# Quantised multi-head cross-attention, output projection and gated feed-forward block

A Trainium2 kernel in raw Bass, and a series of changes to it. Each change is traced through the code, then its result is given.

During setup, TensorE projects the query rows and group 0 of the keys and values, and VectorE, ScalarE and GpSimd quantise them. Attention then runs over 200 query tiles: each tile gets four score chunks that alternate between `PS[0]` and `PS[1]`, an `Exp` on ScalarE into 8-bit `Pr`, and a value product in `PO`. The 46 key/value units of each later head group are computed on a step plan, from a four-slot ring `CT` that SP fills: the first four of group 1 run before the score chunks, in `PK` and `PO`, and the others between the chunks, through PSUM bank `PK`. The output projection starts during the last head group's tiles and the feed-forward block follows, each over 13 row tiles. Each engine runs its own instruction stream, and explicit semaphore counts order engines, DMAs and reused buffers.

## The inputs

The reference program's inputs, by name, type and shape:

~~~text
x: float32 [16, 100, 512]
ctx_2048: float32 [16, 361, 512]
L0_xattn_Wq: float32 [512, 512]
L0_xattn_bq: float32 [512]
L0_xattn_Wkv: float32 [512, 1024]
L0_xattn_bkv: float32 [1024]
L0_xattn_Wp: float32 [512, 512]
L0_xattn_bp: float32 [512]
L0_ffn_w13: float32 [2816, 512]
L0_ffn_w2: float32 [512, 1408]
L0_ffn_norm_w: float32 [1408]
~~~

## The kernel

This version passes the check below. Parts that the changes do not touch are left out, as marked.

~~~python
from contextlib import ExitStack
import numpy as np
import concourse.bass as bass
from concourse import mybir
F32, BF16, F16 = mybir.dt.float32, mybir.dt.bfloat16, mybir.dt.float16
I8, U8, U16, F32R = mybir.dt.int8, mybir.dt.uint8, mybir.dt.uint16, mybir.dt.float32r
ALU = mybir.AluOpType
ACT = mybir.ActivationFunctionType
X = mybir.AxisListType.X
P = 128
TOK, C, KEYS, H, HD = 1600, 512, 5776, 16, 32
FF = 1408
NK = C // P
NF = FF // P
NT = -(-TOK // P)
LAST = TOK - (NT - 1) * P
FULL = NT - 1
NU = -(-KEYS // P)
ULAST = KEYS - (NU - 1) * P
KP = NU * P
GH = 4
NG = H // GH
GC = GH * HD
PAIRT = 2 * FULL + 1
NA = H // 2 * PAIRT
PHASE = GH // 2 * PAIRT
PARTS = 3
WPARTS = 2
PV_PART = (0, 12, 24, 36, NU)
NPV = len(PV_PART) - 1
VT_LO = (0, 16, 32)
K_CAST, K_SPLIT, K_STORE = 1, 2, 3
LAG = 4
VRING = 4
PAD_SCORE = 1.0e30
CHUNK = 1536
CW = [min(CHUNK, KEYS - c) for c in range(0, KEYS, CHUNK)]
NC_ = len(CW)
ODD_HEAD_AT, EVEN_HEAD_AT = [1, 3, 5, 6, 8], [15, 16, 18, 20, 22]
OUT_AT = 7
NB = 4
BATCH = [list(range(b, min(b + NB, NU))) for b in range(0, NU, NB)]
NBT = len(BATCH)
WSP = 4
WP_AT = (NG - 1) * PHASE - 4
BP_AT = WP_AT + 7
EARLY_W = {0: (NG - 1) * PHASE + 8, 1: NA - PAIRT + 2, 2: NA - PAIRT + 10}
DEEP = 4
FRONT = 4
DONE_CH = (NG - 1) * GC
ROWS_AT = [(NG - 1) * PHASE + 10 + 3 * t for t in range(NT)]
GSPLIT = 640
W2_SPLIT = [(0, 4), (4, 8), (8, NF)]
RING = 4
MAGIC = 12582912.0
Q_AFTER = {b: [b] if b < 9 else [] for b in range(NBT)}
Q_AFTER[NBT - 1] = list(range(9, NT))
Q_HEAD = 9
LN255 = float(np.log(255.0))
EPS = 1e-5
F16_UNIT = float(2.0 ** 24)
QSCALE = float(1.0 / np.sqrt(np.float32(HD)))
def plan_units():
    steps, start = {}, 0
    for g in range(1, NG):
        for u in range(NU):
            steps[g, u] = start + u if g > 1 else -1 if u < NB else u - NB - (u - NB) // 7
        start = steps[g, NU - 1] + 7
    return steps
STEP_OF_UNIT = plan_units()
UNITS = {}
for _unit, _step in STEP_OF_UNIT.items():
    UNITS.setdefault(_step, []).append(_unit)
def tile_of(i):
    p, j = divmod(i, PAIRT)
    if j == 2 * FULL:
        return p, [(2 * p, FULL * P, LAST, 0), (2 * p + 1, FULL * P, LAST, LAST)]
    return p, [(2 * p + j // FULL, (j % FULL) * P, P, 0)]
class Chain:
    def __init__(self, eng, sem):
        self.eng, self.sem, self.n = eng, sem, 0
    def mark(self, ins):
        self.n += 1
        ins.then_inc(self.sem, 1)
    def sync(self):
        self.eng.wait_ge(self.sem, self.n)
    def link(self, ins):
        self.mark(ins)
        self.sync()
def build(nc, x, ctxt, ctxl, Wq, bq, Wkv, bkv, Wp, bp, w13T, w2T, norm_w, eye, Qd, Kd, Od, Rd, out):
    ctx = ExitStack()
    with ctx:
        def sb(name, shape, dt):
            return ctx.enter_context(nc.sbuf_tensor(name, shape, dt))
        def sem(name):
            return ctx.enter_context(nc.semaphore(name))
        ident = sb("ident", [P, P], F32)
        ones = sb("ones", [P, P], BF16)
        BK3 = sb("BK3", [P, C], BF16)
        BV = sb("BV", [P, NG], F32)
        SV = sb("SV", [P, NG], F32)
        VMX = sb("VMX", [P, 2, NBT], F32)
        VS3 = sb("VS3", [P, 2, 3], F32)
        SQN = sb("SQN", [P, NT, H], F32)
        SQP = sb("SQP", [P, H // 2], F32)
        ZB = sb("ZB", [P, NA], F32)
        RZ = sb("RZ", [P, NA], F32)
        MN = sb("MN", [P, 2, NC_], F32)
        MS = sb("MS", [P, 2, 1], F32)
        MJ = sb("MJ", [P, NC_], F32)
# ... lines 111 to 113 left out
        am = sb("am", [P, 3, H], F32)
        kam = sb("kam", [P, 2, 2, NB * GH], F32)
        sc = sb("sc", [P, DEEP, 16], F32)
        stage = ExitStack()
        def tmp(name, shape, dt, scope=stage):
            return scope.enter_context(nc.sbuf_tensor(name, [P] + shape, dt))[:]
        def ring(name, n, shape, dt, scope=stage):
            return [tmp(f"{name}{r}", shape, dt, scope) for r in range(n)]
        CT = ring("CT", RING, [NK, P], F32)
        KB = ring("KB", 2, [NB, GH, HD + 1], F32)
        VV = ring("VV", 2, [NB * P], F32)
        KI = tmp("KI", [NB, GC], I8)
        KD = tmp("KD", [NB, GC], F32)
        KE = tmp("KE", [NB, GC], F32)
        KS = tmp("KS", [NB, GH, P], BF16)
        VV += [tmp(f"VV{b}", [NB * P], F32) for b in range(2, 5)]
        VB = ring("VB", VRING, [NB * P], BF16)
        WG = tmp("WG", [NK, 2, GC], F32)
        VI = [tmp("VI0", [NU, GC], BF16)]
        KT, QT = [None, None], [None, None]
        for r in (1, 0):
            KT[r], QT[r] = tmp(f"KT{r}", [KEYS], BF16), tmp(f"QT{r}", [NT * P], BF16)
        with ExitStack() as early:
            BK = tmp("BK", [C], F32, early)
            BR = tmp("BR", [C], F32, early)
            BH = tmp("BH", [C], BF16, early)
            BM = tmp("BM", [C], BF16, early)
            BL = tmp("BL", [C], BF16, early)
            BQ = tmp("BQ", [C], F32, early)
        S = ring("S", 2, [KP], F32)
        Pr = ring("Pr", 2, [NU // 2, P, 2], U8)
        PP = ring("PP", 2, [NU // 2, P], U16)
        with ExitStack() as early:
            VF = tmp("VF", [KP], F32, early)
        PT = ring("PT", 2, [NU, P], U16)
        VI.append(tmp("VI1", [NU, GC], BF16))
        with ExitStack() as early:
            WQ = tmp("WQ", [NK, C], F32, early)
            XT = ring("XT", 2, [C], F32, early)
            XN = ring("XN", 2, [C], F32, early)
            XNT = ring("XNT", 2, [NK, P], F32, early)
            QF = tmp("QF", [H, HD], F32, early)
            QS = ring("QS", 2, [H, P], BF16, early)
# ... lines 157 to 160 left out
        with ExitStack() as early:
            OL = ring("OL", 2, [DONE_CH], F32, early)
            XR = ring("XR", 2, [C], F32, early)
            XO = ring("XO", 2, [C], F32, early)
            OT = tmp("OT", [NK - 1, P], F32, early)
        BP, BPT = XO[0], XO[1].bitcast(BF16)[:, 0:C]
        BP3 = BK3[:, :]
        XIF = [tmp("XIF0", [NK, P], F32R)]
        XI = [tmp("XI0", [C], BF16)]
        XB = ring("XB", 2, [C], F32)
        Y = tmp("Y", [C], F32)
        X1 = [tmp("X10", [C], F32)]
        XIT = tmp("XIT", [NK, P], BF16)
        OT3 = tmp("OT3", [P], F32)
        tmp("PADA", [16], F32)
        AO = tmp("AO", [NT, 2, 2 * HD], F32)
# ... lines 177 to 179 left out
        WP = tmp("WP", [NK, C], F32, stage)
# ... lines 181 to 185 left out
        IQF = ring("IQF", 2, [NF, P], F32R, stage)
        WN = tmp("WN", [FF], F32, stage)
        G = tmp("G", [FF], F32, stage)
        GW = tmp("GW", [FF], F32, stage)
        IQ = tmp("IQ", [FF], BF16, stage)
        IQT = tmp("IQT", [NF, P], BF16, stage)
        YO = ring("YO", 2, [C], F32, stage)
# ... lines 193 to 195 left out
        TG = tmp("TG", [FF], F32, stage)
        XIF.append(tmp("XIF1", [NK, P], F32R, stage))
        def halves(k):
            low = 0 if k == 2 else 1
            return W13[:, k, 1 - low, :], W13[:, k, low, :], W13F[:, k, low, :]
        PS = [ctx.enter_context(nc.psum_tensor(f"PS{i}", [P, CHUNK], F32)) for i in range(2)]
        PO = ctx.enter_context(nc.psum_tensor("PO", [P, C], F32))
        PK = ctx.enter_context(nc.psum_tensor("PK", [P, C], F32))
# ... lines 204 to 209 left out
        M = {n: sem(n) for n in names}
# ... lines 211 to 218 left out
        def unit_rows(u):
            return ULAST if u == NU - 1 else P
        def unit_bank(g, u):
            if g == 0 or STEP_OF_UNIT[g, u] < 0:
                return (PO if u % 2 else PK)[:, 0:2 * GC]
            half = g * NU + u - first_of_step(g, u)
            return PK[:, half * 2 * GC:(half + 1) * 2 * GC]
        def rows(t):
            return LAST if t == FULL else P
        def first_of_step(g, u):
            a, b = UNITS[STEP_OF_UNIT[g, u]][0]
            return a * NU + b
        def last_of_step(g, u):
            a, b = UNITS[STEP_OF_UNIT[g, u]][-1]
            return a * NU + b
# ... lines 234 to 243 left out
        def _(sp):
            def load_unit(g, u):
                k = g * NU + u
                n = unit_rows(u)
                if k >= RING:
                    sp.wait_ge(M["s_ku"], k - RING + 1)
                sp.dma_start(CT[k % RING][:, :, 0:n], ctxl if u == NU - 1 else ctxt[u]).then_inc(s_ct[k % RING], 16)
            def store_k(g, b):
                kb, us = g * NBT + b, BATCH[b]
                full = len(us) - (us[-1] == NU - 1)
                sp.wait_ge(M["s_kp"], kb + 1)
                sp.wait_ge(M["s_kh"], kb + 1)
                sp.dma_start(Kd[g, us[0] * P:(us[0] + full) * P].rearrange("(n p) h c -> p n (h c)", p=P),
                             KS[:, 0:full].rearrange("p n h c -> p n (h c)")).then_inc(M["s_kd"], 16)
                if full < len(us):
                    sp.dma_start(Kd[g, KEYS - ULAST:KEYS], KS[0:ULAST, full]).then_inc(M["s_kl"], 16)
            def load_wg(g):
                if g:
                    sp.wait_ge(M["s_ku"], g * NU)
                sp.dma_start(WG[:, :, 0, :], wkv_v[:, :, g * GC:(g + 1) * GC]).then_inc(M["s_wg"], 16)
                sp.dma_start(WG[:, :, 1, :], wkv_v[:, :, C + g * GC:C + (g + 1) * GC]).then_inc(M["s_wg1"], 16)
            def turn_v(g, b):
                kb, us = g * NBT + b, BATCH[b]
                sp.wait_ge(M["s_vg"], kb - NBT + 1)
                if b == 0 and g >= 2:
                    sp.wait_ge(M["s_pv"], PHASE * (g - 1))
                sp.dma_start_transpose(VI[g % 2][:, us[0]:us[-1] + 1, :],
                                       VB[kb % VRING][:, 0:len(us) * P]).then_inc(s_vb[kb % VRING], 16)
            def load_x(t):
                s = M[f"s_x{t % 2}"]
# ... lines 274 to 281 left out
            def load_head(h, piece):
                if piece == 0:
                    if h >= 3:
                        sp.wait_ge(M["s_qk"], NC_ * PAIRT * ((h - 3) // 2 + 1))
                    first = Q_HEAD * P if h == 0 else 0
                    sp.dma_start_transpose(QT[h % 3][:, first:].rearrange("p (a n) -> p a n", a=1),
                                           Qd[first:, h, :]).then_inc(s_qt[h % 3], 16)
                    return
                c0, w = (piece - 1) * CHUNK, CW[piece - 1]
                if h % GH == 0:
                    batches = (c0 + w) // (NB * P) if piece < NC_ else NBT
                    sp.wait_ge(M["s_kd"], 16 * (NBT * (h // GH) + batches))
                    if piece == NC_:
                        sp.wait_ge(M["s_kl"], 16 * (h // GH + 1))
                sp.dma_start_transpose(KT[h % 3][:, c0:c0 + w].rearrange("p (a n) -> p a n", a=1),
                                       Kd[h // GH, c0:c0 + w, h % GH, :]).then_inc(s_kt[h % 3], 16)
            def store_q(t):
                sp.wait_ge(M["s_qs"], t + 1)
                sp.dma_start(Qd[t * P:(t + 1) * P], QS[t % 2]).then_inc(M[f"s_qd{t % 2}"], 16)
            load_wg(0)
            load_unit(0, 0)
            sp.dma_start(BK, bkv[0:C].partition_broadcast(P)).then_inc(M["s_bk"], 16)
            sp.dma_start(ident[:, :], eye).then_inc(M["s_bk"], 16)
            load_x(0)
            for u in range(1, RING):
                load_unit(0, u)
            load_x(1)
            sp.dma_start(WQ, Wq.rearrange("(k p) c -> p k c", p=P)).then_inc(M["s_w"], 16)
# ... lines 310 to 314 left out
            for b in range(NBT):
                if b >= 3:
                    store_k(0, b - 3)
                while nxt < min(NU, NB * b + 7):
                    load_unit(0, nxt)
                    nxt += 1
                for t in Q_AFTER[b][:1]:
                    if 3 <= t + 3 < NT:
                        load_x(t + 3)
                if b:
                    for t in Q_AFTER[b - 1]:
                        store_q(t)
                if b in (7, 9):
                    load_head(0, (b - 5) // 2)
            sp.wait_ge(M["s_qd0"], 16 * (-(-Q_HEAD // 2)))
            sp.wait_ge(M["s_qd1"], 16 * (Q_HEAD // 2))
            sp.dma_start_transpose(QT[0][:, 0:Q_HEAD * P].rearrange("p (a n) -> p a n", a=1),
                                   Qd[0:Q_HEAD * P, 0, :]).then_inc(M["s_q0"], 16)
            store_k(0, NBT - 3)
            load_wg(1)
            for u in UNITS[-1]:
                load_unit(*u)
            store_k(0, NBT - 2)
            store_q(Q_HEAD)
            load_head(0, 3)
            store_k(0, NBT - 1)
            store_q(Q_HEAD + 1)
            load_head(0, NC_)
            for t in range(Q_HEAD + 2, NT):
                store_q(t)
            def store_out(p):
                sp.wait_ge(M["s_nrm"], p + 1)
                sp.dma_start(Od[:, 2 * HD * p:2 * HD * (p + 1)].rearrange("(t p) c -> p t c", p=P),
                             AO[:, :, p % 2, :]).then_inc(M[f"s_ao{p % 2}"], 16)
            def load_rows(t):
                if t == 0:
                    sp.wait_ge(M["s_ao0"], 16 * (H // 4 - 1))
                    sp.wait_ge(M["s_ao1"], 16 * (H // 4 - 1))
                if t >= 2:
                    sp.wait_ge(M["r_tp"], t - 1)
                sp.dma_start(OL[t % 2], Od[t * P:(t + 1) * P, 0:DONE_CH]).then_inc(M[f"r_ol{t % 2}"], 16)
            def load_x_rows(t):
                if t >= 2:
                    sp.wait_ge(M["r_pr"], t - 1)
                sp.dma_start(XR[t % 2][0:rows(t), :], x_v[t * P:t * P + rows(t), :]).then_inc(M[f"r_x{t % 2}"], 16)
            def store_rows(t):
                sp.wait_ge(M["r_xo"], t + 1)
                sp.dma_start(Rd[t * P:t * P + rows(t), :], XO[t % 2][0:rows(t), :]).then_inc(M[f"r_st{t % 2}"], 16)
            def load_base(t):
                sp.wait_ge(M[f"r_st{t % 2}"], 16 * (t // 2 + 1))
                sp.wait_ge(*((M["f_x1"], t - 1) if t >= 2 else (M["r_pr"], NT - 1 + (t == 0))))
                sp.dma_start(XB[t % 2][0:rows(t), :], Rd[t * P:t * P + rows(t), :]).then_inc(M[f"f_xb{t % 2}"], 16)
            def load_w13(k, e):
                cols = slice(e * 2 * FF // WSP, (e + 1) * 2 * FF // WSP)
                sp.dma_start(halves(k)[2][:, cols], w13T[k * P:(k + 1) * P, cols]).then_inc(M[f"f_w{k % 2}"], 16)
            for n, lo in enumerate(VT_LO):
                sp.wait_ge(M["s_vt"], n + 1)
                hi = VT_LO[n + 1] if n + 1 < len(VT_LO) else NU
                sp.dma_start_transpose(VI[0][:, lo:hi, :],
                                       VI[1][:, lo:hi, :].rearrange("p u c -> p (u c)")).then_inc(M["s_vi"], 16)
            sp.wait_ge(M["s_qd0"], 16 * (-(-NT // 2)))
            sp.wait_ge(M["s_qd1"], 16 * (NT // 2))
            load_head(0, 0)
            for s in range(3):
                for g, u in UNITS[s]:
                    load_unit(g, u)
            for i in range(NA):
                p, j = divmod(i, PAIRT)
                for g, u in UNITS.get(i + 3, []):
                    if u == 0:
                        load_wg(g)
                    load_unit(g, u)
                for g, b in dve_batches.get(i - K_STORE, []):
                    store_k(g, b)
                if j == OUT_AT and 0 < p < H // 2 - 1:
                    store_out(p - 1)
                if i + 3 in ROWS_AT:
                    load_rows(ROWS_AT.index(i + 3))
# ... lines 393 to 453 left out
        def _(pe):
            def unit(g, u, slices=range(NK)):
                k = g * NU + u
                n = unit_rows(u)
                if 0 in slices:
                    pe.wait_ge(s_ct[k % RING], 16 * (k // RING + 1))
                    if u == 0:
                        pe.wait_ge(M["s_wg"], 16 * (g + 1))
                        pe.wait_ge(M["s_wg1"], 16 * (g + 1))
                    done = first_of_step(g, u) if g and STEP_OF_UNIT[g, u] >= 0 else k - 1
                    if done > 0:
                        pe.wait_ge(M["s_kve"], done)
                bank = unit_bank(g, u)
                for c in slices:
                    for d in range(2 * (c % 2), 2 * (c % 2) + 2):
                        if c < 2:
                            pe.matmul(bank[0:n, 0:GC], CT[k % RING][:, d, 0:n], WG[:, d, 0, :], start=(d == 0), stop=False)
                        else:
                            last = pe.matmul(bank[:, GC:GC + n], WG[:, d, 1, :], CT[k % RING][:, d, 0:n],
                                             start=(d == 0), stop=(d == NK - 1))
                    if c == 1:
                        if k == 0:
                            pe.wait_ge(M["s_b3"], 1)
                        pe.matmul(bank[0:n, 0:GC], ones[:, 0:n], BK3[:, g * GC:(g + 1) * GC], start=False, stop=True)
                if NK - 1 in slices:
                    last.then_inc(M["s_ku"], 1)
            pe.wait_ge(M["cst"], 1)
            def x_transpose(t):
                pe.wait_ge(M["s_xn"], t + 1)
                if t:
                    pe.wait_ge(M["s_tpe"], t)
                for c in range(NK):
                    last = pe.transpose(PS[0][:, c * P:(c + 1) * P], XN[t % 2][:, c * P:(c + 1) * P], ident[:, :])
                last.then_inc(M["s_tp"], 1)
            def query(t):
                pe.wait_ge(M["s_tpe"], t + 1)
                if t == 0:
                    pe.wait_ge(M["s_w"], 16 * 2)
                if t:
                    pe.wait_ge(M["s_qe"], t)
                for c in range(NK):
                    last = pe.matmul(PS[1][:, 0:C], XNT[t % 2][:, c, :], WQ[:, c, :],
                                     start=(c == 0), stop=(c == NK - 1))
                last.then_inc(M["s_q"], 1)
            for b in range(NBT):
                for u in BATCH[b]:
                    unit(0, u)
                if b == 0:
                    pe.wait_ge(M["s_bk"], 16 * 2)
                    x_transpose(0)
                for t in Q_AFTER[b]:
                    query(t)
                    if t + 1 < NT:
                        x_transpose(t + 1)
            for u in UNITS[-1]:
                unit(*u)
            def scores(i, c):
                n = NC_ * i + c
                _, segs = tile_of(i)
                if c == 0:
                    for h, *_r in segs:
                        pe.wait_ge(s_kt[h % 3], 16 * NC_ * (h // 3 + 1))
                        if h == 0 and i < Q_HEAD:
                            pe.wait_ge(M["s_q0"], 16)
                        else:
                            pe.wait_ge(s_qt[h % 3], 16 * (h // 3 + 1))
                if n >= 2:
                    pe.wait_ge(M["s_ev"], n - 1)
                for f in range(0, CW[c], 512):
                    w = min(512, CW[c] - f)
                    for h, q0, r, p0 in segs:
                        last = pe.matmul(PS[n % 2][p0:p0 + r, f:f + w], QT[h % 3][0:PARTS * HD, q0:q0 + r],
                                         KT[h % 3][0:PARTS * HD, c * CHUNK + f:c * CHUNK + f + w],
                                         start=True, stop=True)
                last.then_inc(M["s_qk"], 1)
            def values(i, part):
                _, segs = tile_of(i)
                g = i // PHASE
                h = segs[0][0] % GH
                w = HD * len(segs)
                pe.wait_ge(M["s_un"], NPV * i + part + 1)
                if part == 0:
                    if i % PHASE == 0:
                        for r in range(VRING if g else 0):
                            pe.wait_ge(s_vb[r], 16 * (NBT * g // VRING))
                        pe.wait_ge(M["s_vi"], 16 * len(VT_LO))
                    pe.wait_ge(*((M["s_pve"], i) if i else (M["s_kve"], NU + NB)))
                for u in range(*PV_PART[part:part + 2]):
                    last = pe.matmul(PO[:, 0:w], PT[i % 2][:, u, :].bitcast(F16),
                                     VI[g % 2][:, u, h * HD:h * HD + w], start=(u == 0), stop=(u == NU - 1))
                last.then_inc(M["s_pv"] if part == NPV - 1 else M["s_pvp"], 1)
            def rows_turn(t, k):
                if k == 0:
                    pe.wait_ge(M[f"r_ol{t % 2}"], 16 * (t // 2 + 1))
                    pe.wait_ge(*((M["r_xo"], t) if t else (M["s_kve"], NG * NU)))
                last = pe.transpose(PK[:, k * P:(k + 1) * P], OL[t % 2][:, k * P:(k + 1) * P], ident[:, :])
                if k == NK - 2:
                    last.then_inc(M["r_tp"], 1)
            def rows_product(t, piece):
                n, cols = rows(t), slice(piece // NK * (C // 2), (piece // NK + 1) * (C // 2))
                k = piece % NK
                if piece == 0:
                    pe.wait_ge(M["s_wp"], NK)
                    pe.wait_ge(M["r_ot"], t + 1)
                if k < NK - 1:
                    for half in range(0, P, n):
                        pe.matmul(PK[0:n, cols], OT[:, k, half:half + n], WP[:, k, cols],
                                  start=(k == 0 and half == 0), stop=False)
                    return
                if piece == NK - 1:
                    if t == 0:
                        pe.wait_ge(M["r_b3"], 1)
                    pe.wait_ge(M[f"r_x{t % 2}"], 16 * (t // 2 + 1))
                pe.matmul(PK[0:n, cols], ident[0:n, 0:n], XR[t % 2][0:n, cols], start=False, stop=False)
                last = pe.matmul(PK[0:n, cols], ones[:, 0:n], BP3[:, cols], start=False, stop=True)
                if piece == 2 * NK - 1:
                    last.then_inc(M["r_pr"], 1)
            def front_turn(t):
                if t == 0:
                    pe.wait_ge(M["s_nr0"], 1)
                pe.wait_ge(*((M["f_x1"], t) if t else (M["r_xo"], NT)))
                pe.transpose(PK[:, 0:P], AO[:, t].rearrange("p a c -> p (a c)"), ident[:, :]).then_inc(M["f_tp"], 1)
            for i in range(NA):
                units = UNITS.get(i, [])
                for c in range(NC_):
                    scores(i, c)
                    if i == NA - 1 and c == 0:
# ... lines 581 to 583 left out
                    work = [(unit_, k) for unit_ in units for k in range(NK)]
                    for unit_, k in work[c * len(units):(c + 1) * len(units)]:
                        unit(*unit_, [k])
                    if c < NK - 1 and i in ROWS_AT:
                        rows_turn(ROWS_AT.index(i), c)
# ... lines 589 to 593 left out
            def transposes(t):
                if t == 2:
                    pe.wait_ge(M["s_pve"], NA)
                if t == FRONT:
                    pe.wait_ge(M["s_nrm"], H // 2)
                pe.wait_ge(M["f_tpe"], t)
                pe.transpose(PO[:, 0:P], AO[:, t].rearrange("p a c -> p (a c)"), ident[:, :]).then_inc(M["f_tp"], 1)
            def expand(t, half):
                n = rows(t)
                XF = XIF[t % 2]
                if half == 0:
                    pe.wait_ge(M["f_xif"], t + 1)
                if t:
                    pe.wait_ge(M["f_g" if half else "f_rl"], t)
                cols = range(0, FF, 512)
                for f, c in [(f, c) for c in range(NK) for f in cols] if t == 0 else [(f, c) for f in cols for c in range(NK)]:
                    w = min(512, FF - f)
                    if t == 0 and half == 0 and f == 0:
                        pe.wait_ge(M["f_lo"], c + 1)
                    for a in range(WPARTS):
                        last = pe.matmul(PS[half][0:n, f:f + w], XF[:, c, 0:n],
                                         W13[:, c, a, half * FF + f:half * FF + f + w],
                                         start=(c == 0 and a == 0), stop=(c == NK - 1 and a == WPARTS - 1))
                last.then_inc(M["f_up" if half else "f_up0"], 1)
            def project(t):
                n = rows(t)
# ... lines 620 to 624 left out
                for half in range(0, P, n):
                    last = pe.matmul(PK[0:n, :], OT3[:, half:half + n], WP[:, NK - 1, :], start=(half == 0),
                                     stop=(half + n == P))
                last.then_inc(M["f_pr"], 1)
            def last_values(i):
                for c in range(NPV):
                    values(i, c)
# ... lines 632 to 642 left out
            for s in range(2, NT + 3):
# ... lines 644 to 649 left out
                if 0 <= s - 3:
                    t, n = s - 3, rows(s - 3)
                    pe.wait_ge(M["f_iqf"], t + 1)
                    if t == 0:
                        pe.wait_ge(M["f_lo"], NK + len(W2_SPLIT))
                    if s < NT:
                        pe.wait_ge(M["f_x1"], s + 1)
                    else:
                        pe.wait_ge(M["f_yo"], t)
                    for k in range(NF):
                        for a in range(WPARTS):
                            last = pe.matmul(PK[0:n, :], IQF[t % 2][:, k, 0:n], W2[:, k, a, :],
                                             start=(k == 0 and a == 0), stop=(k == NF - 1 and a == WPARTS - 1))
                    last.then_inc(M["f_dn"], 1)
                if s + 1 < NT:
                    transposes(s + 1)
# ... lines 666 to 668 left out
        def _(act):
            def unit_out(g, u):
                k = g * NU + u
                n = unit_rows(u)
                kb = g * NBT + u // NB
                act.wait_ge(M["s_ku"], last_of_step(g, u) + 1 if g and STEP_OF_UNIT[g, u] >= 0 else k + 1)
                if u % NB == 0:
                    if kb >= 2:
                        act.wait_ge(M["s_kr"], kb - 1)
                    if g >= 2:
                        act.wait_ge(M["s_vg"], (g - 2) * NBT + u // NB + 1)
                if k == 0:
                    act.wait_ge(M["s_bv"], 16 * NG)
                bank = unit_bank(g, u)
                act.activation(KB[kb % 2][0:n, u % NB, :, 0:HD], bank[0:n, 0:GC].rearrange("p (h d) -> p h d", d=HD), ACT.Copy)
                v_to = VV[u // NB][:, u % NB * P:u % NB * P + n] if g else VF[:, u * P:u * P + n]
                act.activation(v_to, bank[:, GC:GC + n], ACT.Identity, bias=BV[:, g:g + 1]).then_inc(M["s_kve"], 1)
            def k_round(g, b):
                kb, n = g * NBT + b, len(BATCH[b])
# ... lines 688 to 694 left out
            def k_high(g, b):
                kb, n = g * NBT + b, len(BATCH[b])
                if kb:
                    act.wait_ge(M["s_kd"], 16 * kb)
                if b == 0 and g:
                    act.wait_ge(M["s_kl"], 16 * g)
                for a, (full, done) in enumerate(((KD, "s_k6"), (KE, "s_k8"))):
                    act.wait_ge(M[done], kb + 1)
                    top = full[:, 0:n, :].bitcast(BF16).rearrange("p n (h d w) -> p n h d w", d=HD, w=2)[:, :, :, :, 1]
                    last = act.activation(KS[:, 0:n, :, a * HD:(a + 1) * HD], top, ACT.Copy)
                last.then_inc(M["s_kh"], 1)
            act.wait_ge(M["cst"], 1)
            def x_sqrt(t):
                act.wait_ge(M["s_sd"], t + 1)
                act.activation(sd[:, t % 2, 0:1], mv[:, t % 2, 1:2], ACT.Sqrt).then_inc(M["s_act"], 1)
            def x_transposed(t):
                act.wait_ge(M["s_tp"], t + 1)
                if t >= 2:
                    act.wait_ge(M["s_q"], t - 1)
                act.activation(XNT[t % 2].rearrange("p a b -> p (a b)"), PS[0][:, 0:C], ACT.Copy).then_inc(M["s_tpe"], 1)
            def value_ints(n):
                lo = VT_LO[n]
                hi = VT_LO[n + 1] if n + 1 < len(VT_LO) else NU
                act.wait_ge(M["s_vr"], 1)
                eight = Pr[0].rearrange("p t q b -> p (t q b)").bitcast(I8)[:, lo * P:hi * P]
                act.activation(eight, VF[:, lo * P:hi * P], ACT.Copy, scale=VS3[:, 0, 2:3]).then_inc(M["s_v8"], 1)
                act.wait_ge(M["s_v8"], n + 1)
                act.activation(VI[1][:, lo:hi, :].rearrange("p u c -> p (u c)"), eight, ACT.Copy).then_inc(M["s_vt"], 1)
            x_sqrt(0)
            x_sqrt(1)
# ... lines 725 to 740 left out
            for t in Q_AFTER[NBT - 1][1:]:
# ... lines 742 to 745 left out
                if t == Q_HEAD + 1:
                    k_high(0, NBT - 1)
            for n in range(len(VT_LO)):
                value_ints(n)
            def values_out(i):
# ... lines 751 to 755 left out
                if j == 0 and p >= 2:
                    act.wait_ge(M[f"s_ao{p % 2}"], 16 * (p // 2))
                if len(segs) == 1:
                    act.activation(AO[:, j % FULL, p % 2, (j // FULL) * HD:(j // FULL + 1) * HD], PO[:, 0:HD],
                                   ACT.Copy).then_inc(M["s_pve"], 1)
                else:
                    act.activation(AO[0:LAST, FULL, p % 2, 0:HD], PO[0:LAST, 0:HD], ACT.Copy)
                    act.activation(AO[LAST:P, FULL, p % 2, HD:2 * HD], PO[LAST:P, HD:2 * HD],
                                   ACT.Copy).then_inc(M["s_pve"], 1)
            def rows_turned(t):
                act.wait_ge(M["r_tp"], t + 1)
                if t:
                    act.wait_ge(M["r_pr"], t)
                act.activation(OT, PK[:, 0:DONE_CH].rearrange("p (a b) -> p a b", b=P), ACT.Copy).then_inc(M["r_ot"], 1)
            def rows_out(t):
                n = rows(t)
                act.wait_ge(M["r_pr"], t + 1)
                if t >= 2:
                    act.wait_ge(M[f"r_st{t % 2}"], 16 * (t // 2))
                act.activation(XO[t % 2][0:n, :], PK[0:n, :], ACT.Copy).then_inc(M["r_xo"], 1)
            for u in UNITS[-1] + UNITS[0]:
                unit_out(*u)
            def transposed(t):
                act.wait_ge(M["f_tp"], t + 1)
                if t:
                    act.wait_ge(M["f_pr"], t)
                act.activation(OT3, (PK if t < 2 else PO)[:, 0:P], ACT.Copy).then_inc(M["f_tpe"], 1)
            def root(t):
                n = rows(t)
                act.wait_ge(M["f_sd1"], t + 1)
                act.activation(sd[0:n, 0, 0:1], mv[0:n, 0, 1:2], ACT.Sqrt).then_inc(M["f_sd1d"], 1)
            for i in range(NA):
                act.wait_ge(M["s_mx"], i + 1)
                if i < 2:
                    act.wait_ge(M["s_pad"], i + 1)
                if i >= 2:
                    act.wait_ge(s_tr[i % 2], 16 * (i // 2))
                act.activation(Pr[i % 2].rearrange("p t q b -> p t b q"),
                               S[i % 2].rearrange("p (t b q) -> p t b q", b=2, q=P), ACT.Exp, bias=MS[:, i % 2, 0:1],
                               scale=-1.0, accum_out=ZB[:, i:i + 1]).then_inc(M["s_exp"], 1)
                for g, b in dve_batches.get(i - K_SPLIT, []):
                    k_high(g, b)
                for g, b in dve_batches.get(i - K_CAST, []):
                    k_round(g, b)
                for u in UNITS.get(i + 1, []):
                    unit_out(*u)
                if i - 1 in ROWS_AT:
                    rows_out(ROWS_AT.index(i - 1))
# ... lines 804 to 809 left out
            def split_w2(n):
                lo, hi = W2_SPLIT[n]
                act.wait_ge(M["f_w2"], 16)
                act.wait_ge(M["f_hi"], NK + n)
                act.activation(W2[:, lo:hi, 0, :], W2F[:, lo:hi], ACT.Copy).then_inc(M["f_hi"], 1)
# ... lines 815 to 840 left out
        def _(v):
            chain = Chain(v, M["s_dve"])
            link = chain.link
            link(v.memset(ones[:, :], 1.0))
            for a in range(2):
                link(v.memset(KB[a], 127.0e-8))
# ... lines 847 to 857 left out
            link(v.tensor_tensor(BL, BR, BM, ALU.subtract))
            link(v.tensor_scalar(BK3[:, :], BH, ident[:, 0:1], None, ALU.mult))
            link(v.scalar_tensor_tensor(BK3[:, :], BM, ident[:, 1:2], BK3[:, :], ALU.mult, ALU.add))
            v.scalar_tensor_tensor(BK3[:, :], BL, ident[:, 2:3], BK3[:, :], ALU.mult, ALU.add).then_inc(M["s_b3"], 1)
            def batch(g, b):
                kb = g * NBT + b
                us = BATCH[b]
                n = len(us)
                w = (n - 1) * P + unit_rows(us[-1])
                K_ = kam[:, kb % 2]
                v.wait_ge(M["s_kve"], g * NU + us[-1] + 1)
                if kb >= 2:
                    v.wait_ge(M["s_k6"], kb - 1)
                chain.mark(v.tensor_reduce(K_[:, 0, 0:n * GH], KB[kb % 2][:, 0:n].rearrange("p n h d -> p (n h) d"),
                                           X, ALU.max, apply_absolute_value=True))
                yield
                vals = VV[b][:, 0:w] if g else VF[:, us[0] * P:us[0] * P + w]
# ... lines 875 to 880 left out
            def v_step(g):
                T = VS3[:, g % 2]
                link(v.tensor_reduce(T[:, 0:1], VMX[:, g % 2, :], X, ALU.max))
                link(v.tensor_scalar(T[:, 1:2], T[:, 0:1], 1.0 / 127.0, 1e-8, ALU.mult, ALU.max))
                link(v.tensor_scalar(SV[:, g:g + 1], T[:, 1:2], F16_UNIT, None, ALU.mult))
                v.reciprocal(T[:, 2:3], T[:, 1:2]).then_inc(M["s_vr"], 1)
                v.wait_ge(M["s_vr"], g + 1)
# ... lines 888 to 898 left out
            def finish(stages):
                for _ in stages:
                    pass
# ... lines 902 to 904 left out
            def query(t):
                j = t % 2
                if t:
                    v.wait_ge(M["s_qs"], t)
                v.wait_ge(M["s_q"], t + 1)
                qf = QF.rearrange("p h d -> p (h d)")
                v.tensor_tensor(qf, PS[1][:, 0:C], BQ, ALU.add).then_inc(M["s_qe"], 1)
                v.wait_ge(M["s_qe"], t + 1)
                link(v.tensor_reduce(am[:, 0, :], QF, X, ALU.max, apply_absolute_value=True))
                link(v.tensor_scalar(am[:, 1, :], am[:, 0, :], 1.0 / 127.0, 1e-8 / QSCALE, ALU.mult, ALU.max))
                v.tensor_scalar(SQN[:, t, :], am[:, 1, :], -QSCALE / 127.0, None, ALU.mult)
                link(v.reciprocal(am[:, 2, :], am[:, 1, :]))
                link(v.tensor_tensor(QF, QF, am[:, 2, :].unsqueeze(2).to_broadcast([P, H, HD]), ALU.mult))
                link(v.tensor_scalar(QF, QF, MAGIC, None, ALU.add))
                if t >= 2:
                    v.wait_ge(M[f"s_qd{j}"], 16 * (t // 2))
                v.tensor_scalar(QS[j][:, :, 0:PARTS * HD].rearrange("p h (a d) -> p h a d", a=PARTS),
                                QF.unsqueeze(2).to_broadcast([P, H, PARTS, HD]), -MAGIC, None,
                                ALU.add).then_inc(M["s_qs"], 1)
# ... lines 924 to 970 left out
            def low_part(k):
                high, low, full = halves(k)
                v.wait_ge(M["f_hi"], k + 1)
                v.wait_ge(M["f_lo"], k)
                v.tensor_tensor(low, full, high.bitcast(F32), ALU.subtract).then_inc(M["f_lo"], 1)
            def split_w2(n):
                lo, hi = W2_SPLIT[n]
                v.wait_ge(M["f_hi"], NK + n + 1)
                v.wait_ge(M["f_lo"], NK + n)
                v.tensor_tensor(W2[:, lo:hi, 1, :], W2F[:, lo:hi], W2[:, lo:hi, 0, :].bitcast(F32),
                                ALU.subtract).then_inc(M["f_lo"], 1)
            def add_residual(t):
                n = rows(t)
                v.wait_ge(M[f"f_xb{t % 2}"], 16 * (t // 2 + 1))
                v.wait_ge(M["f_pr"], t + 1)
                v.tensor_tensor(X1[t % DEEP][0:n, :], PK[0:n, :], XB[t % 2][0:n, :], ALU.add).then_inc(M["f_x1"], 1)
            def token_stats(t):
                n, q = rows(t), t % DEEP
                v.wait_ge(M["f_x1"], t + 1)
                link(v.bn_stats(st[0:n, 0, 0:6], X1[q][0:n, :]))
                link(v.bn_aggr(mv[0:n, 0, :], st[0:n, 0, 0:6]))
                v.tensor_scalar(mv[0:n, 0, 1:2], mv[0:n, 0, 1:2], EPS, None, ALU.add).then_inc(M["f_sd1"], 1)
            def quantise_tokens(t):
                n, q = rows(t), t % DEEP
                S_ = sc[0:n, q, :]
# ... lines 996 to 1015 left out
            def hidden(t):
                n = rows(t)
                S_ = sc[0:n, t % DEEP, :]
# ... lines 1019 to 1073 left out
        def _(gp):
            link = Chain(gp, M["s_pool"]).link
            def k_scale(g, b):
                kb, n = g * NBT + b, len(BATCH[b])
                m = n * GH
                gp.wait_ge(M["s_kr"], kb + 1)
                KA = KB[kb % 2][:, 0:n].rearrange("p n h d -> p (n h) d")[:, :, 0:HD]
                gp.tensor_tensor(KA, KA, kam[:, kb % 2, 1, 0:m].unsqueeze(2).to_broadcast([P, m, HD]),
                                 ALU.mult).then_inc(M["s_kn"], 1)
# ... lines 1083 to 1112 left out
            def scale_wp(k):
                gp.wait_ge(M["f_c"], 16 * NK)
                gp.wait_ge(M["s_vr"], NG)
                gp.tensor_scalar(WP[:, k, :], WP[:, k, :], SV[:, k:k + 1], 1.0, ALU.mult, ALU.mult).then_inc(M["s_wp"], 1)
            def bias_parts(part):
# ... lines 1118 to 1131 left out
                else:
                    gp.tensor_tensor(BP3, BP3, BPT, ALU.add).then_inc(M["r_b3"], 1)
            def normalise(p):
                a = AO[:, :, p % 2, :]
                final = p == H // 2 - 1
                gp.wait_ge(M["s_pve"], PAIRT * (p + 1))
                gp.wait_ge(M["s_rz"], p + 1 + final)
                r = RZ[:, p * PAIRT:(p + 1) * PAIRT]
# ... lines 1140 to 1147 left out
            def normalise_front():
                a = AO[:, :, (H // 2 - 1) % 2, :]
                gp.wait_ge(M["s_pve"], NA - PAIRT + FULL + FRONT)
                gp.wait_ge(M["s_rz"], H // 2)
                gp.wait_ge(M["s_nrm"], H // 2 - 1)
                for m in range(2):
                    w = a[:, 0:FRONT, m * HD:(m + 1) * HD]
                    r = RZ[:, NA - PAIRT + m * FULL:NA - PAIRT + m * FULL + FRONT]
                    last = gp.tensor_tensor(w, w, r.unsqueeze(2).to_broadcast([P, FRONT, HD]), ALU.mult)
                last.then_inc(M["s_nr0"], 1)
            def unpack(i, part):
                t0, t1 = PV_PART[part] // 2, PV_PART[part + 1] // 2
# ... lines 1160 to 1165 left out
            def split_w13(k):
                high, low, full = halves(k)
                gp.wait_ge(M[f"f_w{k % 2}"], 16 * WSP * (k // 2 + 1))
                gp.tensor_scalar(high, full, 1.0, 0.0, ALU.mult, ALU.add).then_inc(M["f_hi"], 1)
                gp.wait_ge(M["f_hi"], k + 1)
                gp.tensor_tensor(low, full, high.bitcast(F32), ALU.subtract).then_inc(M["f_lo"], 1)
# ... lines 1172 to 1216 left out
_INS = ["x", "ctxt", "ctxl", "Wq", "bq", "Wkv", "bkv", "Wp", "bp", "w13T", "w2T", "norm_w", "eye"]
def kernel(x, ctx_2048, L0_xattn_Wq, L0_xattn_bq, L0_xattn_Wkv, L0_xattn_bkv, L0_xattn_Wp, L0_xattn_bp,
# ... lines 1219 to 1233 left out
    args = [nc.dram_tensor(n, arrays[n].shape, F32, kind="ExternalInput").ap() for n in _INS]
    scratch = [
        nc.dram_tensor("q_rows", (NT * P, H, P), BF16, kind="Internal").ap(),
        nc.dram_tensor("k_rows", (NG, KEYS, GH, P), BF16, kind="Internal").ap(),
        nc.dram_tensor("attn_out", (NT * P, C), F32, kind="Internal").ap(),
        nc.dram_tensor("base_rows", (NT * P, C), F32, kind="Internal").ap(),
    ]
    out = nc.dram_tensor("out", (TOK, C), F32, kind="ExternalOutput").ap()
# ... lines 1242 to 1245 left out
~~~

## The check

Each version is built for the chip and then run in the instruction-level simulator with its race detector on. The run must end, and the outputs must be finite and agree with the reference within bounds. A version can fail by a data race (a PSUM bank conflict among them), a semaphore race, a deadlock, NaN or inf, wrong values, a read of memory that it has not written, or a refusal by the build. The simulator fills memory that was never written with NaN and refuses most reads of bytes that still belong to an earlier tile.

## Change 1, to the kernel above

This one passes the check and is taken as given; some later changes start from it.

~~~diff
--- before.py
+++ after.py
@@ -64,7 +64,7 @@
     steps, start = {}, 0
     for g in range(1, NG):
         for u in range(NU):
-            steps[g, u] = start + u if g > 1 else -1 if u < NB else u - NB - (u - NB) // 7
+            steps[g, u] = start + u - (u // 16 if g > 1 else u // 6)
         start = steps[g, NU - 1] + 7
     return steps
 STEP_OF_UNIT = plan_units()
@@ -332,8 +332,9 @@
                                    Qd[0:Q_HEAD * P, 0, :]).then_inc(M["s_q0"], 16)
             store_k(0, NBT - 3)
             load_wg(1)
-            for u in UNITS[-1]:
-                load_unit(*u)
+            for s in range(3):
+                for g, u in UNITS[s]:
+                    load_unit(g, u)
             store_k(0, NBT - 2)
             store_q(Q_HEAD)
             load_head(0, 3)
@@ -375,9 +376,6 @@
             sp.wait_ge(M["s_qd0"], 16 * (-(-NT // 2)))
             sp.wait_ge(M["s_qd1"], 16 * (NT // 2))
             load_head(0, 0)
-            for s in range(3):
-                for g, u in UNITS[s]:
-                    load_unit(g, u)
             for i in range(NA):
                 p, j = divmod(i, PAIRT)
                 for g, u in UNITS.get(i + 3, []):
@@ -505,8 +503,6 @@
                     query(t)
                     if t + 1 < NT:
                         x_transpose(t + 1)
-            for u in UNITS[-1]:
-                unit(*u)
             def scores(i, c):
                 n = NC_ * i + c
                 _, segs = tile_of(i)
@@ -517,6 +513,8 @@
                             pe.wait_ge(M["s_q0"], 16)
                         else:
                             pe.wait_ge(s_qt[h % 3], 16 * (h // 3 + 1))
+                if n == 1:
+                    pe.wait_ge(M["s_qe"], NT)
                 if n >= 2:
                     pe.wait_ge(M["s_ev"], n - 1)
                 for f in range(0, CW[c], 512):
@@ -773,7 +771,7 @@
                 if t >= 2:
                     act.wait_ge(M[f"r_st{t % 2}"], 16 * (t // 2))
                 act.activation(XO[t % 2][0:n, :], PK[0:n, :], ACT.Copy).then_inc(M["r_xo"], 1)
-            for u in UNITS[-1] + UNITS[0]:
+            for u in UNITS[0]:
                 unit_out(*u)
             def transposed(t):
                 act.wait_ge(M["f_tp"], t + 1)
@@ -788,6 +786,8 @@
                 act.wait_ge(M["s_mx"], i + 1)
                 if i < 2:
                     act.wait_ge(M["s_pad"], i + 1)
+                if i == 0:
+                    act.wait_ge(M["s_vt"], len(VT_LO))
                 if i >= 2:
                     act.wait_ge(s_tr[i % 2], 16 * (i // 2))
                 act.activation(Pr[i % 2].rearrange("p t q b -> p t b q"),
~~~

## Change 2, on top of change 1

~~~diff
--- before.py
+++ after.py
@@ -535,7 +535,7 @@
                         for r in range(VRING if g else 0):
                             pe.wait_ge(s_vb[r], 16 * (NBT * g // VRING))
                         pe.wait_ge(M["s_vi"], 16 * len(VT_LO))
-                    pe.wait_ge(*((M["s_pve"], i) if i else (M["s_kve"], NU + NB)))
+                    pe.wait_ge(*((M["s_pve"], i) if i else (M["s_kve"], NU)))
                 for u in range(*PV_PART[part:part + 2]):
                     last = pe.matmul(PO[:, 0:w], PT[i % 2][:, u, :].bitcast(F16),
                                      VI[g % 2][:, u, h * HD:h * HD + w], start=(u == 0), stop=(u == NU - 1))
~~~

The change lowers the `s_kve` count that `values` awaits before its first tile from `NU + NB` to `NU`. Two things are to be checked: whether every unit that `unit_bank` places in `PO` is evicted once `s_kve` reaches `NU`, and whether no group 1 unit uses `PO` under the present step plan.

`unit_bank` returns `PO` only in its first branch, for an odd `u` in group 0 or at a negative step. In group 0 these are units 1, 3, up to 45, and unit 45 is the 46th and last of the group. Each `unit_out` raises `s_kve` by one on its second activation, and ScalarE takes units in order; the Trainium skill's page "PSUM — Partial Sum Buffer" calls that queue strict FIFO. A count of `NU`, 46, therefore includes the eviction of unit 45, and all group 0 reads of `PO` are over.

The plan gives group 1 `u - u // 6`, whose smallest value is 0, and groups 2 and 3 start at 45 and 95. No step is negative, so every later unit gets a slice of `PK`. Counts 47 to 50, which the old threshold also awaited, belong to `(1, 0)` to `(1, 3)` and concern `PK` alone. `unit` itself guards that bank with `first_of_step`. From the second tile on, `values` waits on `s_pve`, so `PO` stays ordered.

Verdict: it passes the check.

Result: the version passed the check.

## Change 3, on top of change 2

~~~diff
--- before.py
+++ after.py
@@ -376,6 +376,9 @@
             sp.wait_ge(M["s_qd0"], 16 * (-(-NT // 2)))
             sp.wait_ge(M["s_qd1"], 16 * (NT // 2))
             load_head(0, 0)
+            for s in range(3):
+                for g, u in UNITS[s]:
+                    load_unit(g, u)
             for i in range(NA):
                 p, j = divmod(i, PAIRT)
                 for g, u in UNITS.get(i + 3, []):
~~~

The change adds, after `load_head(0, 0)`, a loop that loads the units of steps 0 to 2, while the earlier loop stays. Two things are to be checked: whether the counts of `s_ct` still match the thresholds in `unit`, and whether each write into a `CT` slot is ordered against the matmuls that read that slot.

Units `(1, 0)`, `(1, 1)` and `(1, 2)` are `k` 46, 47 and 48, in slots 2, 3 and 0. The first load of `k` 46 is the twelfth into slot 2 and brings `s_ct[2]` to 192, the threshold of that unit. The added load brings it to 208, which is the threshold of `(1, 4)`, `k` 50. The counts run one load ahead, leaving step 4 free to multiply stale rows.

The added load of `(1, 0)` waits for `s_ku` at 46 - 4 + 1 = 43, which says that unit 42 has left slot 2. `unit(1, 0)` reads `CT[2]` through step 0 and raises `s_ku` to 47 only with its last slice. TensorE may start it on the first load's 192. SP's other waits, `s_vt`, `s_qd0` and `s_qd1` among them, concern setup work and follow none of these matmuls. The second write of `CT[2]` is thus unordered against their reads.

This is met first: step 3 needs the load in SP trip 0, behind the duplicates, so step 4 comes later. The overwrite alone repeats the same `ctxt[0]` bytes and would not alter values on a chip.

Verdict: it fails with a data race.

Result: the version failed with a data race.

~~~text
RaceCondition: Single-core race (core 0)
WRITE(CT2) without proper synchronization with prior op READ(CT2) which is PE instruction #533, but this WRITE is only synchronized with PE instructions through #518. The current op is SDMA packets on HWDGE queue of SP (qSPDynamicHW) engines 0,1,2,3,4,5,6,7,8,9,10,11,12,13,14,15 (#110 on engine 0).
Prior Instruction I-2381 :  PE Matmult out=[dt.float32@PK_set+128:[[512, 128], [1, 128]]] in=[dt.float32@CT2_set:[[512, 128], [1, 128]], dt.float32@WG_set+128:[[1024, 128], [1, 128]]] start_tensor_calc=True stop_tensor_calc=False tile_size=(128, 128) tile_position=(0, 0) 
[cut]
~~~

## Change 4, on top of change 2

~~~diff
--- before.py
+++ after.py
@@ -332,9 +332,6 @@
                                    Qd[0:Q_HEAD * P, 0, :]).then_inc(M["s_q0"], 16)
             store_k(0, NBT - 3)
             load_wg(1)
-            for s in range(3):
-                for g, u in UNITS[s]:
-                    load_unit(g, u)
             store_k(0, NBT - 2)
             store_q(Q_HEAD)
             load_head(0, 3)
@@ -376,6 +373,9 @@
             sp.wait_ge(M["s_qd0"], 16 * (-(-NT // 2)))
             sp.wait_ge(M["s_qd1"], 16 * (NT // 2))
             load_head(0, 0)
+            for s in range(3):
+                for g, u in UNITS[s]:
+                    load_unit(g, u)
             for i in range(NA):
                 p, j = divmod(i, PAIRT)
                 for g, u in UNITS.get(i + 3, []):
@@ -513,8 +513,6 @@
                             pe.wait_ge(M["s_q0"], 16)
                         else:
                             pe.wait_ge(s_qt[h % 3], 16 * (h // 3 + 1))
-                if n == 1:
-                    pe.wait_ge(M["s_qe"], NT)
                 if n >= 2:
                     pe.wait_ge(M["s_ev"], n - 1)
                 for f in range(0, CW[c], 512):
@@ -786,8 +784,6 @@
                 act.wait_ge(M["s_mx"], i + 1)
                 if i < 2:
                     act.wait_ge(M["s_pad"], i + 1)
-                if i == 0:
-                    act.wait_ge(M["s_vt"], len(VT_LO))
                 if i >= 2:
                     act.wait_ge(s_tr[i % 2], 16 * (i // 2))
                 act.activation(Pr[i % 2].rearrange("p t q b -> p t b q"),
~~~

The change moves the loads of steps 0 to 2 behind `load_head(0, 0)` and removes the waits on `s_qe` and `s_vt`. Two things are to be checked: whether `s_ct` orders the last query's read of `PS[1]` before the scores of `n == 1`, and whether `s_ku` orders `value_ints` on `Pr[0]` before the first `Exp`.

`UNITS[0]` holds `(1, 0)`, `k` 46 in slot 2. In step 0 TensorE issues `scores(0, 0)`, then slice 0 of that unit, which waits for `s_ct[2]` at 192, then `scores(0, 1)`, which is `n == 1`. The twelfth load into slot 2 makes up 192, and SP now issues it after `s_qd0` reaches 112. That is seven even stores, `store_q(12)` among them. This store waits for `s_qs` at 13, which VectorE raises only after its own wait on `s_qe` at 13. The read of `PS[1]` in `query(12)` is therefore complete before TensorE passes the `s_ct[2]` wait.

For `Pr[0]`, the same load also stands behind the `VT_LO` loop, whose last `sp.wait_ge(M["s_vt"], n + 1)` asks for 3. `value_ints(2)` gives the third count on the completion of its read. `unit(1, 0)` raises `s_ku` to 47 with its last slice, and `unit_out(1, 0)`, ahead of the first `Exp` on ScalarE, waits for 47. The read therefore ends before the `Exp` can start. The slot guards, `s_ku` at 43 to 45, are group 0 counts and block nothing.

Verdict: it passes the check.

Result: the version passed the check.

## Change 5, to the kernel above

~~~diff
--- before.py
+++ after.py
@@ -505,8 +505,6 @@
                     query(t)
                     if t + 1 < NT:
                         x_transpose(t + 1)
-            for u in UNITS[-1]:
-                unit(*u)
             def scores(i, c):
                 n = NC_ * i + c
                 _, segs = tile_of(i)
@@ -517,6 +515,8 @@
                             pe.wait_ge(M["s_q0"], 16)
                         else:
                             pe.wait_ge(s_qt[h % 3], 16 * (h // 3 + 1))
+                if n == 1:
+                    pe.wait_ge(M["s_qe"], NT)
                 if n >= 2:
                     pe.wait_ge(M["s_ev"], n - 1)
                 for f in range(0, CW[c], 512):
~~~

The change removes the TensorE loop over `UNITS[-1]` and adds a wait on `s_qe` before the scores of `n == 1`. Two things are to be checked: whether every `s_ku` and `s_kve` threshold for group 1 can still be reached, and whether `PS[1]` is free of query results when those scores write it.

In this plan `UNITS[-1]` holds `(1, 0)` to `(1, 3)`, `k` 46 to 49. SP still loads them, needing `s_ku` at 43 to 46, which group 0 supplies. With the loop gone TensorE never runs them, so after setup `s_ku` stands at 46, and the next unit in its stream is `(1, 4)` in step 0. SP loads that unit as `k` 50, slot 2, after `sp.wait_ge(M["s_ku"], k - RING + 1)`, which asks for 47.

TensorE issues `scores(0, 0)` and then slice 0 of `(1, 4)`, which waits for `s_ct[2]` at 16 * 13 = 208. The load of `k` 46 left that count at 192, and only the load of `k` 50 adds the next 16. SP holds that load until `s_ku` is 47, and the unit that would raise it is the one TensorE is waiting to start. ScalarE also stops, in `unit_out(1, 0)`, on `s_ku` at 47, so `s_kve` stays at 46.

For `PS[1]`, the `s_qe` wait would order the scores after the query read, but TensorE never reaches `n == 1`. The circle is closed.

Verdict: it deadlocks.

Result: the version deadlocked.

~~~text
DeadlockException: Deadlock detected!
simulate(): machine quiescent with 15 timeline(s) still parked — deadlock:
  Core 0: PE waits for SP, SP waits for PE.
  Core 0: PE is stuck at I-2359 (EventSemaphore, just before kernel.py:470): s_ct2 (Sem203) is 192 and must be >= 208. SP I-271 (DMACopy, kernel.py:250) would add 16, but SP is stuck at it; 33 more instructions would add to it.
  Core 0: SP is stuck at I-271 (DMACopy,
~~~

## Change 6, on top of change 1

~~~diff
--- before.py
+++ after.py
@@ -332,9 +332,6 @@
                                    Qd[0:Q_HEAD * P, 0, :]).then_inc(M["s_q0"], 16)
             store_k(0, NBT - 3)
             load_wg(1)
-            for s in range(3):
-                for g, u in UNITS[s]:
-                    load_unit(g, u)
             store_k(0, NBT - 2)
             store_q(Q_HEAD)
             load_head(0, 3)
@@ -376,6 +373,9 @@
             sp.wait_ge(M["s_qd0"], 16 * (-(-NT // 2)))
             sp.wait_ge(M["s_qd1"], 16 * (NT // 2))
             load_head(0, 0)
+            for s in range(3):
+                for g, u in UNITS[s]:
+                    load_unit(g, u)
             for i in range(NA):
                 p, j = divmod(i, PAIRT)
                 for g, u in UNITS.get(i + 3, []):
@@ -513,8 +513,6 @@
                             pe.wait_ge(M["s_q0"], 16)
                         else:
                             pe.wait_ge(s_qt[h % 3], 16 * (h // 3 + 1))
-                if n == 1:
-                    pe.wait_ge(M["s_qe"], NT)
                 if n >= 2:
                     pe.wait_ge(M["s_ev"], n - 1)
                 for f in range(0, CW[c], 512):
@@ -786,8 +784,6 @@
                 act.wait_ge(M["s_mx"], i + 1)
                 if i < 2:
                     act.wait_ge(M["s_pad"], i + 1)
-                if i == 0:
-                    act.wait_ge(M["s_vt"], len(VT_LO))
                 if i >= 2:
                     act.wait_ge(s_tr[i % 2], 16 * (i // 2))
                 act.activation(Pr[i % 2].rearrange("p t q b -> p t b q"),
~~~

The change moves the loads of steps 0 to 2 behind the `s_qd0` and `s_qd1` waits and removes the waits on `s_qe` and `s_vt`. Two things are to be checked: whether `unit` in step 0 orders the last query's read of `PS[1]` before the scores of `n == 1`, and whether `unit_out` orders `value_ints` on `Pr[0]` before the first `Exp`.

Slice 0 of `unit(1, 0)` lies between `scores(0, 0)` and `scores(0, 1)` in the TensorE stream, since `work[0:1]` is taken in the trip `c == 0`. It begins with `pe.wait_ge(s_ct[k % RING], 16 * (k // RING + 1))`, which for `k` 46 means slot 2 at 192, twelve loads. SP now issues the twelfth behind `s_qd0` at 112 and `s_qd1` at 96, all 13 query stores. `store_q(12)` needs `s_qs` at 13, and VectorE produces that count only after `s_qe` has reached 13 through its add on `PS[1]`. When `n == 1` is written, the last query read has completed.

On ScalarE, `unit_out(1, 0)` comes before the `Exp` loop and waits for `s_ku` at 47. That count comes from slice 3 of `unit(1, 0)`, which follows the `s_ct[2]` wait, and the load behind it follows SP's wait for `s_vt` at 3. The third count of `s_vt` is the completion of the last activation of `value_ints(2)`, the final setup reader of `Pr[0]`. ScalarE cannot reach the first `Exp` without that completion, so both buffers are free.

Verdict: it passes the check.

Result: the version passed the check.

## Change 7, to the kernel above

~~~diff
--- before.py
+++ after.py
@@ -517,6 +517,8 @@
                             pe.wait_ge(M["s_q0"], 16)
                         else:
                             pe.wait_ge(s_qt[h % 3], 16 * (h // 3 + 1))
+                if n == 1:
+                    pe.wait_ge(M["s_qe"], NT)
                 if n >= 2:
                     pe.wait_ge(M["s_ev"], n - 1)
                 for f in range(0, CW[c], 512):
~~~

The change makes TensorE wait for `s_qe` to reach `NT` before the scores of `n == 1`. Two things are to be checked: whether `s_qe` reaches `NT` from work that does not depend on those scores, and whether every `query` product that raises it is issued earlier in the TensorE stream.

`s_qe` is raised by one instruction per query tile, the VectorE add on `PS[1][:, 0:C]`, for `t` from 0 to 12, so it tops out at 13, which is `NT`. The add waits for `s_q` at `t + 1` and for `s_qs` at `t`. The instruction that raises `s_qs` also waits for an earlier store of the same `QS` slot, which SP issues before its `for i in range(NA)` loop. These are setup counts, and none is raised by the scores of `n == 1`.

`Q_AFTER` gives batches 0 to 8 one query each, batches 9 and 10 none, and batch 11 the tiles 9 to 12: 13 products in the setup loop, ahead of `scores` in the TensorE stream. Between `scores(0, 0)` and `n == 1` TensorE also runs slice 0 of `(1, 4)`, which waits for `s_ct[2]` at 208. SP issues that load only after `s_qd0` reaches 112, with `store_q(12)` included, so `s_qe` is already 13 when the new wait is reached. It blocks nothing.

Verdict: it passes the check.

Result: the version passed the check.

## Change 8, to the kernel above

~~~diff
--- before.py
+++ after.py
@@ -537,7 +537,7 @@
                         for r in range(VRING if g else 0):
                             pe.wait_ge(s_vb[r], 16 * (NBT * g // VRING))
                         pe.wait_ge(M["s_vi"], 16 * len(VT_LO))
-                    pe.wait_ge(*((M["s_pve"], i) if i else (M["s_kve"], NU + NB)))
+                    pe.wait_ge(*((M["s_pve"], i) if i else (M["s_kve"], NU)))
                 for u in range(*PV_PART[part:part + 2]):
                     last = pe.matmul(PO[:, 0:w], PT[i % 2][:, u, :].bitcast(F16),
                                      VI[g % 2][:, u, h * HD:h * HD + w], start=(u == 0), stop=(u == NU - 1))
~~~

The change lowers the `s_kve` count that `values` awaits before its first tile from `NU + NB` to `NU`. Two things are to be checked: whether the group 1 units of step -1 that use `PO` are evicted before `values` first writes it, and whether the `s_kve` wait in `unit` for step 0 precedes that write.

The units of step -1 are `(1, 0)` to `(1, 3)`, and `unit_bank` puts the odd ones, `k` 47 and 49, in `PO`. A count of 46 on `s_kve` closes group 0 only; both units are evicted when it reaches 50. The reduced wait in `values` does not by itself cover them.

Step 0 holds `(1, 4)`, `k` 50. In its slice 0, `done` is `first_of_step(1, 4)` = 46 + 4 = 50, and `pe.wait_ge(M["s_kve"], done)` stands before its first matmul. That slice runs in the trip `c == 0` of tile 0. `values` for tile 0 uses probabilities from one `Exp` over the whole of `S[0]`, so chunks 1 to 3, issued in later trips, must exist first. ScalarE moreover places `unit_out(1, 4)`, which needs `s_ku` at 51, ahead of that `Exp`. TensorE has thus passed `s_kve` at 50, the very count that `NU + NB` named, before it first writes `PO` for values. The bank is free.

Verdict: it passes the check.

Result: the version passed the check.

## Change 9, on top of change 6

~~~diff
--- before.py
+++ after.py
@@ -332,6 +332,9 @@
                                    Qd[0:Q_HEAD * P, 0, :]).then_inc(M["s_q0"], 16)
             store_k(0, NBT - 3)
             load_wg(1)
+            for s in range(3):
+                for g, u in UNITS[s]:
+                    load_unit(g, u)
             store_k(0, NBT - 2)
             store_q(Q_HEAD)
             load_head(0, 3)
@@ -373,9 +376,6 @@
             sp.wait_ge(M["s_qd0"], 16 * (-(-NT // 2)))
             sp.wait_ge(M["s_qd1"], 16 * (NT // 2))
             load_head(0, 0)
-            for s in range(3):
-                for g, u in UNITS[s]:
-                    load_unit(g, u)
             for i in range(NA):
                 p, j = divmod(i, PAIRT)
                 for g, u in UNITS.get(i + 3, []):
@@ -533,7 +533,7 @@
                         for r in range(VRING if g else 0):
                             pe.wait_ge(s_vb[r], 16 * (NBT * g // VRING))
                         pe.wait_ge(M["s_vi"], 16 * len(VT_LO))
-                    pe.wait_ge(*((M["s_pve"], i) if i else (M["s_kve"], NU + NB)))
+                    pe.wait_ge(*((M["s_pve"], i) if i else (M["s_kve"], NU)))
                 for u in range(*PV_PART[part:part + 2]):
                     last = pe.matmul(PO[:, 0:w], PT[i % 2][:, u, :].bitcast(F16),
                                      VI[g % 2][:, u, h * HD:h * HD + w], start=(u == 0), stop=(u == NU - 1))
~~~

The change moves the loads of steps 0 to 2 back behind `load_wg(1)` and lowers the first `s_kve` threshold in `values` to `NU`. Two things are to be checked: whether `PO` is free once `s_kve` reaches `NU`, and whether some wait still orders the setup reads of `PS[1]` and `Pr[0]` before attention writes them.

All step numbers are non-negative, so among the units only the odd ones of group 0 use `PO`, and the last, unit 45, is the 46th eviction. `s_kve` at `NU` frees the bank.

`PS[1]` holds the product of `query(12)` until the VectorE add reads it and raises `s_qe` to 13. On TensorE `query(12)` waited for `s_qe` at 12. Then `scores(0, 0)` needs `s_kt[0]` at 64 and `s_q0`, and slice 0 of `(1, 0)` needs `s_ct[2]` at 192, `s_wg` and `s_wg1` at 32 and `s_kve` at 46. SP issues those loads before `store_q(11)` and `store_q(12)`, and `s_kve` at 46 follows units that TensorE issues before `query(9)`, so none of them implies the thirteenth read. The scores of `n == 1` have no `s_ev` wait and write the same first bank of `PS[1]`, while VectorE may still be finishing `query(11)`. The add then reads scores in place of query rows. The Trainium skill's page "PSUM — Partial Sum Buffer" also makes the unguarded shared bank an error.

The loads precede SP's `s_vt` waits too, so `Pr[0]` is equally unordered, but its `Exp` needs all four chunks and comes later.

Verdict: it fails with a data race.

Result: the version failed with a data race.

~~~text
PsumBankConflict: PSUM bank conflict (core 0): DVE READ(PS1) and the earlier PE WRITE(PS1) both use PSUM bank 3, partitions 0-31, and nothing orders them: the earlier instruction is PE instruction #524 and engine DVE is only synchronized with PE instructions through #518. Two engines may not access one 2048-byte PSUM bank within the same 32-partition quadrant at the same time, reads included and whether or not their bytes overlap (here partitions 0-127 on PE and 0-127 on DVE): the bank is one single-ported RAM per partition and the hardware does not arbitrate. On trn2 the NEFF runs to completion and NRT reports TRAINIUM_NC_ERROR_TYPE_PSUM_COLLISION (NRT_EXEC_COMPLETED_WITH_ERR, code 1004), a colliding read can return corrupted data and a colliding Activation or DVE write is mostly dropped; measured for every pairing of a PE write, an Activation read or write and a DVE read or write in one block, clean across quadrants and across banks. Order the two with a semaphore wait, or put them on different banks. (neuron-cc's scheduler fences such pairs, in a pass concourse does not run; Tile serializes the accesses to each PSUM bank.)
[cut]
~~~
